# Four attention layers interleaved with mixture-of-experts and feed-forward blocks

A Trainium2 kernel in raw Bass, and a series of changes to it. Each change is traced through the code, then its result is given.

The kernel runs eight phases in `order`: a first normalisation, four attention layers, two expert blocks and one feed-forward block, over eight batches of 256 rows. Each attention phase is one numbered step list from `att_steps`; an engine walks it in order, with a straight prologue, a `Fori` over pairs of batches and straight ends. The sync engine moves data by DMA, including a round trip of the split q and k parts through `q_scr` and `k_scr` into `Qst` and `Kst`. The scalar, vector and gpsimd engines copy PSUM out, take row maxima, split fp32 values into bf16 parts and normalise. Counting semaphores order the engines and the DMAs, with `misc_filled` and `misc_drained` numbering each use of the shared PSUM bank `misc`, and with many buffers doubled by batch parity.

## The inputs

The reference program's inputs, by name, type and shape:

~~~text
x: float32 [8, 256, 128]
ctx_1024: float32 [8, 512, 128]
g_xattn: float32 [2]
g_ffn: float32 [2]
L0_xattn_Wq: float32 [128, 128]
L0_xattn_bq: float32 [128]
L0_xattn_Wk: float32 [128, 128]
L0_xattn_bk: float32 [128]
L0_xattn_Wv: float32 [128, 128]
L0_xattn_bv: float32 [128]
L0_xattn_Wo: float32 [128, 128]
L0_xattn_bo: float32 [128]
L0_ffn_gate_w: float32 [8, 128]
L0_ffn_gate_b: float32 [8]
L0_ffn_w1: float32 [8, 512, 128]
L0_ffn_b1: float32 [8, 512]
L0_ffn_w2: float32 [8, 128, 512]
L0_ffn_b2: float32 [8, 128]
L1_xattn_sa_wq: float32 [128, 128]
L1_xattn_sa_bq: float32 [128]
L1_xattn_sa_wk: float32 [128, 128]
L1_xattn_sa_bk: float32 [128]
L1_xattn_sa_wv: float32 [128, 128]
L1_xattn_sa_bv: float32 [128]
L1_xattn_ln1_g: float32 [128]
L1_xattn_ln1_b: float32 [128]
L1_xattn_ca_wq: float32 [128, 128]
L1_xattn_ca_bq: float32 [128]
L1_xattn_ca_wk: float32 [128, 128]
L1_xattn_ca_bk: float32 [128]
L1_xattn_ca_wv: float32 [128, 128]
L1_xattn_ca_bv: float32 [128]
L1_xattn_ln2_g: float32 [128]
L1_xattn_ln2_b: float32 [128]
L1_xattn_fc1_w: float32 [128, 512]
L1_xattn_fc1_b: float32 [512]
L1_xattn_fc2_w: float32 [512, 128]
L1_xattn_fc2_b: float32 [128]
L1_xattn_ln3_g: float32 [128]
L1_xattn_ln3_b: float32 [128]
L1_ffn_g1: float32 [128]
L1_ffn_g2: float32 [128]
L1_ffn_wq: float32 [128, 128]
L1_ffn_wk: float32 [128, 32]
L1_ffn_wv: float32 [128, 32]
L1_ffn_wo: float32 [128, 128]
L1_ffn_gate: float32 [128, 4]
L1_ffn_w1: float32 [4, 128, 384]
L1_ffn_w2: float32 [4, 384, 128]
L1_ffn_w3: float32 [4, 128, 384]
~~~

## The kernel

This version passes the check below. Parts that the changes do not touch are left out, as marked.

~~~python
from contextlib import ExitStack
import numpy as np
import concourse.bass as bass
import concourse.mybir as mybir
from concourse.alu_op_type import AluOpType as ALU
F32 = mybir.dt.float32
BF16 = mybir.dt.bfloat16
ACT = mybir.ActivationFunctionType
AX = mybir.AxisListType
P = 128
D = 128
B = 8
SQ = 256
QT = SQ // P
SC = 512
HEADS = 16
HD = D // HEADS
PARTS = 3
ROWS = PARTS * PARTS * HD
MROW = 96
KROWS = MROW + PARTS
GH = 4
NG = HEADS // GH
VW = 32
SCALE = float(HD) ** -0.5
RING = 8
BIG = -1.0e30
E0, H0 = 8, 512
E1, H1 = 4, 384
HF = 512
BLK = 512
NBLK = B * SQ // BLK
BT = BLK // P
EPS = 1e-5
EPS_RMS = 1.1920928955078125e-07
class Lin:
    def __init__(self, k, m=0):
        self.k, self.m = k, m
    def __add__(self, o):
        return Lin(self.k + o.k, self.m + o.m) if isinstance(o, Lin) else Lin(self.k + o, self.m)
    def __sub__(self, o):
        return self + (-o)
    def __mul__(self, c):
        return Lin(self.k * c, self.m * c)
    def half(self):
        return Lin(self.k // 2, self.m // 2)
    def odd(self):
        return self.k % 2
    def on(self, j):
        return self.k if j is None or self.m == 0 else j * self.m + self.k
class Att:
    def __init__(self, n, name, keys, own_kv, rope, wo, tail):
        self.n, self.name, self.keys, self.own_kv, self.rope, self.wo, self.tail = n, name, keys, own_kv, rope, wo, tail
        self.kt = keys // P
        self.slots = HEADS * self.kt * SQ // 1024
        self.hps = HEADS // self.slots
        self.gs = self.slots // NG
ATTS = [
    Att(0, "att0", SC, False, False, True, "gate"),
    Att(1, "att1", SQ, True, False, False, "affine"),
    Att(2, "att2", SC, False, False, False, "affine"),
    Att(3, "att3", SQ, True, True, True, "rms"),
]
SLOT0 = [sum(a.slots for a in ATTS[:n]) * B for n in range(4)]
IN0 = [sum((1 if a.own_kv else 2) for a in ATTS[:n]) * 16 * B // 2 for n in range(4)]
def att_steps(a, misc0):
    gs, sl = a.gs, a.slots
    segs = []
    count = [misc0]
    def number(steps, iters):
        uses = sum(s[3] for s in steps)
        out = []
        for kind, b, arg, use in steps:
            out.append((kind, b, arg, Lin(count[0], uses if iters else 0) if use else None))
            count[0] += use
        if iters:
            count[0] += uses * (iters - 1)
        segs.append((iters, out))
    def s_units(b, s, out, u):
        out.append(("S", b, (s, u), 0))
        if u == 1 and s % gs == gs - 1:
            out.append(("maxsplit", b, s // gs, 0))
    def project(b):
        return [("q", b, None, 1), ("k", b, None, 1)]
    def output(b):
        it = {6: [("ctx", b, 0, 1)], 7: [("ctx", b, 1, 1)], 15: [("nT", b, None, 1)]}
        if a.wo:
            it[8] = [("aT", b, None, 1)]
            it[11] = [("proj", b, None, 1)]
            it[14] = [("apply", b, None, 0)]
        else:
            it[8] = [("resid", b, None, 0)]
            it[12] = [("apply", b, None, 0)]
        return it
    def body(b, first, left):
        items = {p: [] for p in range(16)}
        def put(p, *steps):
            items[p] += list(steps)
        put(1, ("maxT", b, 1, 1))
        if left >= 2:
            put(2, ("q", b + 2, None, 1), ("qsplit", b + 2, None, 0))
            put(4, ("k", b + 2, None, 1), ("ksplit", b + 2, 0, 0))
            if a.kt > 2:
                put(9, ("ksplit", b + 2, 1, 0))
        put(5, ("maxT", b, 2, 1))
        if not first:
            for p, st in output(b - 1).items():
                put(p, *st)
            put(15, ("store", b - 1, None, 0))
        put(9, ("maxT", b, 3, 1))
        if left >= 1:
            put(10, ("v", b + 1, None, 1))
            put(13, ("maxT", b + 1, 0, 1))
        out = []
        if left >= 1:
            out.append(("loadqk", b + 1, None, 0))
        if not first:
            out.append(("loadres", b - 1, None, 0))
        for s in range(sl):
            out.append(("E", b, s, 0))
            t = s + 2 * gs
            lead = (b, t) if t < sl else (b + 1, t - sl)
            has = t < sl or left >= 1
            if has:
                s_units(*lead, out, 0)
            per = 16 // sl
            out += items[per * s]
            if s >= gs or not first:
                out.append(("AV", b if s >= gs else b - 1, ((s // gs - 1) % NG, s % gs), 0))
            if has:
                s_units(*lead, out, 1)
            if per == 2:
                out += items[per * s + 1]
        if left >= 3:
            out.append(("loadin", b + 3, None, 0))
        return out
    pre = [("loadin", Lin(b), None, 0) for b in range(2)]
    for b in range(2):
        pre += project(Lin(b)) + [("qsplit", Lin(b), None, 0), ("ksplit", Lin(b), 0, 0)]
        if a.kt > 2:
            pre.append(("ksplit", Lin(b), 1, 0))
        if b == 0:
            pre += [("loadqk", Lin(0), None, 0), ("v", Lin(0), None, 1), ("loadin", Lin(2), None, 0)]
            for s in range(2 * gs):
                for u in range(2):
                    s_units(Lin(0), s, pre, u)
    pre.append(("maxT", Lin(0), 0, 1))
    number(pre, None)
    number(body(Lin(0), True, 7), None)
    iters = (B - 4) // 2
# ... lines 151 to 160 left out
def program(nc, dram, outs):
    es = ExitStack()
    with es:
        def sb(name, shape, dt=F32):
            return es.enter_context(nc.sbuf_tensor(name, shape, dt))
        def sem(name):
            return es.enter_context(nc.semaphore(name))
        def scratch(name, shape, dt=F32):
            return nc.dram_tensor(name, shape, dt, kind="Internal").ap()
        T = B * SQ
# ... lines 171 to 175 left out
        RES = {"att0": ("x", "x1"), "att1": ("z", "y1"), "att2": ("y1", "y2"), "att3": ("z4", "u")}
        NEXT = {"att0": "moe0", "att1": "att2", "att2": "ffn", "att3": "moe1"}
        e_ps = es.enter_context(nc.psum_tensor("e_ps", [P, 2, 1024], F32))
        s_ps = es.enter_context(nc.psum_tensor("s_ps", [P, 2, 512], F32))
        av_ps = es.enter_context(nc.psum_tensor("av_ps", [P, 512], F32))
        misc = es.enter_context(nc.psum_tensor("misc", [P, 512], F32))
# ... lines 182 to 185 left out
        WI = {n: i for i, n in enumerate(("att0_q", "att0_k", "att0_v", "att0_o", "att1_q", "att1_k", "att1_v",
# ... lines 187 to 189 left out
        VI = {n: i for i, n in enumerate(("att0_bo", "att0_bv", "att1_bv", "att2_bv", "att1_g", "att1_b",
                                          "att2_g", "att2_b", "ffn_g", "ffn_b", "g1", "att3_g"))}
        cols = sb("cols", [P, 8])
        CI = {n: i for i, n in enumerate(("att0_q", "att0_k", "att1_q", "att1_k", "att2_q", "att2_k", "fc2_b"))}
# ... lines 194 to 196 left out
        GI = {"att0": 0, "ffn": 1, "moe0": 2, "moe1": 3}
# ... lines 198 to 225 left out
        OT = sb("OT", [P, 2, NG, SQ])
# ... lines 227 to 306 left out
        y_filled = sem("y_filled")
        y_ready = sem("y_ready")
        plan = []
        misc_at = 0
        stored_at = 0
        fstat_at = fnorm_at = fload_at = 0
        hid_at = mask_at = ga_at = gate_at = yb_at = 0
        order = ["norm0", "att0", "moe0", "att1", "att2", "ffn", "att3", "moe1"]
        atts = {a.name: a for a in ATTS}
        for name in order:
            ph = {"name": name, "misc": misc_at, "stored": stored_at}
            if name in atts:
                ph["att"] = atts[name]
                ph["segs"], misc_at = att_steps(atts[name], misc_at)
                stored_at += 2 * 16 * B // 2
            else:
                ph.update(fstat=fstat_at, fnorm=fnorm_at, fload=fload_at, hid=hid_at, mask=mask_at,
                          ga=ga_at, gate=gate_at, y=yb_at)
                misc_at += NBLK * {"norm0": 1, "moe0": 4, "ffn": 2, "moe1": 3}[name]
                stored_at += 16 * NBLK // 2 * {"norm0": 1, "moe0": 3, "ffn": 3, "moe1": 1}[name]
                fload_at += 16 * NBLK // 2 * {"norm0": 1, "moe0": 2, "ffn": 3, "moe1": 3}[name]
                fstat_at += NBLK * {"norm0": 1, "moe0": 1, "ffn": 3, "moe1": 0}[name]
                fnorm_at += NBLK * {"norm0": 1, "moe0": 1, "ffn": 1, "moe1": 0}[name]
# ... lines 330 to 335 left out
        FF = {
# ... lines 337 to 343 left out
        CONSTS = 16 * 6
        WEIGHTS = 16 * (16 + 11)
        WEIGHTS2 = WEIGHTS + 16 * 5
        STORED0 = [next(p["stored"] for p in plan if p["name"] == a.name) for a in ATTS]
        V_USE = {}
        for ph in plan:
            if "att" in ph:
                for iters, steps in ph["segs"]:
                    for st in steps:
                        if st[0] == "v":
                            V_USE[(ph["name"], st[1].k, st[1].m)] = st[3]
        def v_made(a, b):
            if (a.name, b.k, b.m) in V_USE:
                return V_USE[(a.name, b.k, b.m)] + 1
            base = V_USE[(a.name, 2, 2)]
            return Lin(base.k + (b.k - 2) * (base.m // 2) + 1, base.m if b.m else 0)
        def tail_misc(ph, i):
            return FF_ORDER[ph["name"]].index(("nT", i))
        block = es.enter_context(nc.Block())
        def batch_no(a, b):
            return b + B * a.n
        def group_no(a, b, g):
            return (b + B * a.n) * NG + g
        def slot_no(a, b, s):
            return b * a.slots + (SLOT0[a.n] + s)
        def in_count(a, b):
            per = 16 if a.own_kv else 32
            return b.half() * per + (IN0[a.n] + per)
        def value(eng, c, j):
            return c.on(j) if j is None or c.m == 0 else eng.snap(c.on(j))
        def run_att(eng, ph, step_fn):
            for iters, steps in ph["segs"]:
                if iters:
                    with eng.Fori(0, iters) as j:
                        for st in steps:
                            step_fn(ph["att"], st[0], st[1], st[2], st[3], j)
                else:
                    for st in steps:
                        step_fn(ph["att"], st[0], st[1], st[2], st[3], None)
        @block.sync
        def _(sp):
            n_const = [0]
            def const(dst, src):
                sp.dma_start(dst, src).then_inc(const_loaded, 16)
                n_const[0] += 1
            def weight(dst, src):
                sp.dma_start(dst, src).then_inc(weights_loaded, 16)
            const(ident[:, :], dram["ident"])
            const(mask_f[:, :, :], dram["masks"])
            const(gates[:, 0:2], dram["g_xattn"].partition_broadcast(P))
            const(gates[:, 2:4], dram["g_ffn"].partition_broadcast(P))
            const(cols[:, :], dram["cols"])
            const(sel_f[:, :, :], dram["sel"])
            assert n_const[0] * 16 == CONSTS
            count_regs = [sp.alloc_register(f"count{i}") for i in range(2)]
            def early(c, j, i):
                if j is None or c.m == 0:
                    return c.k
                sp.reg_mov(count_regs[i], c.on(j))
                return count_regs[i]
            def load_block(ph, i):
                name, f = ph["name"], FF[ph["name"]]
                par = i % 2
                if i >= 2:
                    sp.wait_ge(out_stored[par], ph["stored"] + 16 * f["stores"] * (i // 2))
                if name != "norm0":
                    sp.dma_start(fin[:, par, :], feat[name][:, i * BLK:(i + 1) * BLK]).then_inc(f_loaded[par], 16)
                blk = slice(i * BLK, (i + 1) * BLK)
                for dst, src in {"norm0": [(fres, "x")], "moe0": [(fres, "x1")], "ffn": [(fres, "y2"), (fres2, "x2")],
                                 "moe1": [(fres, "u"), (fres2, "x3")]}[name]:
                    sp.dma_start(dst[:, par, :, :], rows[src][blk, :].rearrange("(t p) d -> p t d", p=P)) \
                        .then_inc(f_loaded[par], 16)
            def store_block(ph, i):
                name, f, par = ph["name"], FF[ph["name"]], i % 2
                blk = slice(i * BLK, (i + 1) * BLK)
                if f["norm"]:
                    sp.wait_ge(misc_drained, ph["misc"] + tail_misc(ph, i) + 1)
                    nxt = {"norm0": "att0", "moe0": "att1", "ffn": "att3"}[name]
                    sp.dma_start(feat[nxt][:, blk], fT[:, :]).then_inc(out_stored[par], 16)
                else:
                    sp.wait_ge(y_ready, ph["y"] + i + 1)
                    sp.wait_ge(f_norm, 3 * NBLK + i + 1)
                for src, dst in {"norm0": [], "moe0": [(ft1, "x2"), (ft2, "z")], "ffn": [(ft2, "x3"), (ft3, "z4")],
                                 "moe1": [(ft1, "out")]}[name]:
                    sp.dma_start(rows[dst][blk, :].rearrange("(t p) d -> p t d", p=P), src[:, :, :]) \
                        .then_inc(out_stored[par], 16)
            def att_step(a, kind, b, arg, m, j):
                n = batch_no(a, b)
                par = b.odd()
                if kind == "loadin":
                    at = value(sp, b, j)
                    if b.m or b.k >= 2:
                        sp.wait_ge(misc_filled, v_made(a, b - 2).on(j))
                    src = feat[a.name].rearrange("p (b c) -> b p c", c=SQ)
                    sp.dma_start(inT[:, par, :], src[at]).then_inc(in_loaded[par], 16)
                    if not a.own_kv:
                        sp.dma_start(ctxT[:, par, :], dram["ctxT"][at]).then_inc(in_loaded[par], 16)
                elif kind == "qsplit":
                    before = early(n.half() * 96, j, 0)
                    sp.wait_ge(q_split, (n + 1).on(j))
                    if n.m or n.k >= 2:
                        sp.wait_ge(qk_loaded[par], before)
                    sp.dma_start(q_scr[par].rearrange("t p c -> p t c"), qp[:, :, :]).then_inc(q_stored[par], 16)
                elif kind == "ksplit" and arg == a.kt // 2 - 1:
                    sp.wait_ge(k_split, (n + 1).on(j))
                    dst = k_scr[par].rearrange("t p c -> p t c")[:, :, 0:a.keys]
                    sp.dma_start(dst[:, 0:3, :], kp[:, :, 0:a.keys]).then_inc(k_stored[par], 16)
                    sp.dma_start(dst[:, 3:5, :], kp[:, 0:2, 0:a.keys]).then_inc(k_stored[par], 16)
                elif kind == "loadqk":
                    stored_q = early((n.half() + 1) * 16, j, 0)
                    stored_k = early((n.half() + 1) * 32, j, 1)
                    if b.m or b.k >= 2:
                        used = value(sp, slot_no(a, b - 1, 0), j)
                        sp.wait_ge(e_filled, used)
                    sp.wait_ge(q_stored[par], stored_q)
                    q_src = q_scr[par].rearrange("t (d h) c -> (t d) h c", h=HEADS)
                    k_src = k_scr[par].rearrange("t (d h) c -> (t d) h c", h=HEADS)
                    w = PARTS * HD
                    for r in range(PARTS):
                        sp.dma_start(Qst[w * r:w * r + w, par, :, :], q_src).then_inc(qk_loaded[par], 16)
                    sp.wait_ge(k_stored[par], stored_k)
                    for r in range(PARTS):
                        sp.dma_start(Kst[w * r:w * r + w, par, :, 0:a.keys],
                                     k_src[HD * r:HD * r + w, :, 0:a.keys]).then_inc(qk_loaded[par], 16)
                elif kind == "maxT":
                    sp.wait_ge(misc_drained, (m + 1).on(j))
                    sp.dma_start(Qst[MROW:MROW + PARTS, par, GH * arg:GH * arg + GH, :], mrow[:, arg % 2, :]) \
                        .then_inc(rows_landed[arg % 2], 16)
                elif kind == "loadres":
                    src = rows[RES[a.name][0]].rearrange("(b t p) d -> b p t d", p=P, t=QT)
                    sp.dma_start(res[:, par, :, :], src[b.on(j)]).then_inc(res_loaded[par], 16)
                elif kind == "nT":
                    at = value(sp, b, j)
                    sp.wait_ge(misc_drained, (m + 1).on(j))
                    dst = rows[RES[a.name][1]].rearrange("(b t p) d -> b p t d", p=P, t=QT)
                    own = newres if a.tail != "affine" else normed
                    sp.dma_start(dst[at], own[:, par, :, :]).then_inc(out_stored[par], 16)
                    dst = feat[NEXT[a.name]].rearrange("p (b c) -> b p c", c=SQ)
                    sp.dma_start(dst[at], nT[:, :]).then_inc(out_stored[par], 16)
            for ph in plan:
                if ph["stored"]:
                    sp.wait_ge(out_stored[0], ph["stored"])
                    sp.wait_ge(out_stored[1], ph["stored"])
                if ph["name"] == "norm0":
                    load_block(ph, 0)
# ... lines 489 to 515 left out
                else:
                    load_block(ph, 0)
                    load_block(ph, 1)
                    for i in range(NBLK):
                        store_block(ph, i)
                        if i + 2 < NBLK:
                            load_block(ph, i + 2)
            sp.wait_ge(out_stored[0], plan[-1]["stored"] + 16 * NBLK // 2)
            sp.wait_ge(out_stored[1], plan[-1]["stored"] + 16 * NBLK // 2)
        @block.gpsimd
        def _(po):
            for tile, value in ((Kst[64:P, :, :, :], 0.0), (Qst[64:P, :, :, :], 0.0), (nhalf[:, :], -0.5),
                                (Vx[:, :, :, :, :], 0.0), (epss[:, 0, :], EPS), (epss[:, 1, :], EPS_RMS), (zero8, 0.0)):
                po.memset(tile, value)
                po.drain()
            po.memset(Kst[MROW:P, :, :, :], 1.0)
            po.drain()
            po.memset(Vx[:, :, :, :, HD:HD + 1], 1.0).then_inc(zeroed, 1)
            def split(src, parts, r, c0, c1, sem_in, count, j):
                po.drain()
                po.wait_ge(sem_in, count)
                po.tensor_tensor(r[:, c0:c1], src[:, c0:c1], parts[:, 0, c0:c1], ALU.subtract)
                po.drain()
                po.tensor_copy(parts[:, 1, c0:c1], r[:, c0:c1])
                po.drain()
                return po.tensor_tensor(parts[:, 2, c0:c1], r[:, c0:c1], parts[:, 1, c0:c1], ALU.subtract)
            def att_step(a, kind, b, arg, m, j):
# ... lines 543 to 549 left out
                elif kind == "maxsplit":
                    g = group_no(a, b, arg)
                    po.drain()
                    po.wait_ge(s_drained, (slot_no(a, b, (arg + 1) * a.gs) * 2).on(j))
                    if g.m or g.k >= 4:
                        po.wait_ge(rows_landed[arg % 2], (g.half() * 16 - 16).on(j))
                    src = nmax[:, arg, :, :]
                    r3 = mres[:, 0, :].rearrange("p (a b) -> p a b", a=QT)
                    r4 = mres[:, 1, :].rearrange("p (a b) -> p a b", a=QT)
                    dst = mparts[:, arg, :, :, :]
                    po.tensor_tensor(dst[:, :, 0, :], src, zero8, ALU.add)
                    po.drain()
                    po.tensor_tensor(r3, src, dst[:, :, 0, :], ALU.subtract)
                    po.drain()
                    po.tensor_copy(dst[:, :, 1, :], r3)
                    po.drain()
                    po.tensor_tensor(dst[:, :, 2, :], r3, dst[:, :, 1, :], ALU.subtract).then_inc(max_split, 1)
                elif kind in ("resid", "proj"):
                    po.drain()
                    po.wait_ge(stats_ready, (n + 1).on(j))
                    rsqrt(QT, 2 if a.tail == "rms" else 1).then_inc(rstd_ready, 1)
            def rsqrt(t, how):
                if how == 2:
                    po.tensor_tensor(rin[:, 0:t], mv[:, 0:t, 0], mv[:, 0:t, 0], ALU.mult)
                    po.drain()
                    po.tensor_tensor(rin[:, 0:t], rin[:, 0:t], mv[:, 0:t, 1], ALU.add)
                    po.drain()
                    po.tensor_tensor(rin[:, 0:t], rin[:, 0:t], epss[:, 1, 0:t], ALU.add)
                else:
                    po.tensor_tensor(rin[:, 0:t], mv[:, 0:t, 1], epss[:, 0, 0:t], ALU.add)
                po.drain()
                return po.tensor_tensor(rstd[:, 0:t], rin[:, 0:t], nhalf[:, 0:t], ALU.pow)
            for ph in plan:
                if "att" in ph:
                    run_att(po, ph, att_step)
                else:
                    f = FF[ph["name"]]
                    for i in range(NBLK):
                        for s in range(f["stats"]):
                            po.drain()
                            po.wait_ge(f_stats, ph["fstat"] + i * f["stats"] + s + 1)
                            rms = ph["name"] == "ffn" and s == 2
                            rsqrt(BT, 2 if rms else 1).then_inc(f_rstd, 1)
        @block.scalar
        def _(act):
            act.wait_ge(const_loaded, CONSTS)
            act.activation(tg[:, :], gates[:, :], ACT.Tanh)
            act.activation(maskb[:, :, :], mask_f[:, :, :], ACT.Copy)
            act.activation(sel_b[:, :, :], sel_f[:, :, :], ACT.Copy)
            act.activation(identb[:, :], ident[:, :], ACT.Copy)
            act.activation(qbias[:, :], cols[:, :], ACT.Copy, scale=SCALE).then_inc(consts_made, 1)
            act.wait_ge(consts_made, 1)
            act.wait_ge(weights_loaded, WEIGHTS)
            def att_step(a, kind, b, arg, m, j):
# ... lines 604 to 613 left out
                elif kind == "AV" and arg[1] == a.gs - 1:
                    act.wait_ge(av_filled, (group_no(a, b, arg[0]) + 1).on(j))
                    act.activation(OT[:, par, arg[0], :], av_ps[:, 0:SQ], ACT.Copy).then_inc(av_drained, 1)
                elif kind == "q" and not a.rope:
                    act.wait_ge(misc_filled, (m + 1).on(j))
                    if n.m or n.k >= 1:
                        act.wait_ge(q_stored[1 - par], ((n + 1).half() * 16).on(j))
                    c = CI[a.name + "_q"]
                    act.activation(qf[:, :], misc[:, 0:SQ], ACT.Identity, bias=qbias[:, c:c + 1], scale=SCALE)
# ... lines 623 to 626 left out
                elif kind == "k" and not a.rope:
                    act.wait_ge(misc_filled, (m + 1).on(j))
                    if n.m or n.k >= 1:
                        act.wait_ge(k_stored[1 - par], ((n + 1).half() * 32).on(j))
                    c = CI[a.name + "_k"]
                    act.activation(kf[:, 0:a.keys], misc[:, 0:a.keys], ACT.Identity, bias=cols[:, c:c + 1])
                    act.activation(kp[:, 0, 0:a.keys], misc[:, 0:a.keys], ACT.Identity, bias=cols[:, c:c + 1]) \
                        .then_inc(k_ready, 1)
                    act.wait_ge(k_ready, (n + 1).on(j))
                    act.sem_inc(misc_drained, 1)
                elif kind == "aT":
                    act.wait_ge(misc_filled, (m + 1).on(j))
                    act.activation(aT[:, :], misc[:, 0:SQ], ACT.Copy).then_inc(misc_drained, 1)
                elif kind == "nT":
                    act.wait_ge(misc_filled, (m + 1).on(j))
                    act.wait_ge(out_stored[1 - par], ((b + 1).half() * 32 + STORED0[a.n]).on(j))
                    act.activation(nT[:, :], misc[:, 0:SQ], ACT.Copy).then_inc(misc_drained, 1)
            def ff_block(ph):
                name, f = ph["name"], FF[ph["name"]]
                for kind, i in FF_STEPS[name]:
                    if kind == "nT":
                        act.wait_ge(misc_filled, ph["misc"] + FF_ORDER[name].index((kind, i)) + 1)
                        act.wait_ge(out_stored[1 - i % 2], ph["stored"] + 16 * f["stores"] * ((i + 1) // 2))
                        act.activation(fT[:, :], misc[:, :], ACT.Copy).then_inc(misc_drained, 1)
                    elif kind == "choose" and name == "moe1":
                        act.wait_ge(exp_in, i + 1)
                        act.activation(lg3[:, :, 0:E1], lg2[:, :, 0:E1], ACT.Exp).then_inc(exp_out, 1)
                    elif kind == "y":
                        act.wait_ge(y_filled, ph["y"] + i + 1)
                        if i:
                            act.wait_ge(misc_filled, ph["misc"] + FF_ORDER[name].index(("back", i - 1)) + 1)
                        bias = cols[:, CI["fc2_b"]:CI["fc2_b"] + 1] if name == "ffn" else 0.0
                        act.activation(ysb[:, :], av_ps[:, :], ACT.Identity, bias=bias).then_inc(y_ready, 1)
                    elif isinstance(kind, tuple) and kind[0] == "h":
                        e, t = kind[1:]
                        c = i * f["hid"] + e * f["tiles"] + t
                        act.wait_ge(hid_filled, ph["hid"] + c + 1)
                        if name == "ffn":
                            if c >= 8:
                                act.wait_ge(gated_used, ph["hid"] + c - 7)
                            act.activation(hid[:, c % 8, :], hid_ps[:, c % 4, :], ACT.Relu,
                                           bias=fc1b[:, t:t + 1]).then_inc(hid_ready, 1)
# ... lines 669 to 684 left out
        def _(ve):
            ve.wait_ge(zeroed, 1)
            ve.wait_ge(consts_made, 1)
            def stats_of(src, t):
                ve.drain()
                for i in range(t):
                    ve.bn_stats(stats[:, i, :], src[:, i, :])
                ve.drain()
                for i in range(t):
                    last = ve.bn_aggr(mv[:, i, :], stats[:, i, :])
                return last
            def apply_norm(dst, src, t, rms=False):
                for i in range(t):
                    if rms:
                        last = ve.tensor_scalar(dst[:, i, :], src[:, i, :], rstd[:, i:i + 1], None, ALU.mult)
                    else:
                        last = ve.tensor_scalar(dst[:, i, :], src[:, i, :], mv[:, i, 0:1], rstd[:, i:i + 1],
                                                ALU.subtract, ALU.mult)
                return last
            def over(v, t):
                return vecs[:, VI[v], :].unsqueeze(1).to_broadcast([P, t, D])
            def att_step(a, kind, b, arg, m, j):
                n = batch_no(a, b)
                par = b.odd()
                if kind == "S":
# ... lines 710 to 714 left out
                    if s % a.gs == 0 and u == 0 and (gn.m or gn.k >= 4):
                        ve.wait_ge(max_split, (gn - 3).on(j))
                    if a.kt == 4:
                        h = s
                        ve.tensor_reduce(nmax[:, g, u, h % GH:h % GH + 1], s_ps[:, u, :], AX.X, ALU.max,
                                         negate=True).then_inc(s_drained, 1)
                    else:
                        h = 2 * s + u
                        ve.tensor_reduce(nmax[:, g, :, h % GH:h % GH + 1],
                                         s_ps[:, u, :].rearrange("p (t k) -> p t k", t=QT), AX.X, ALU.max,
                                         negate=True).then_inc(s_drained, 1)
                elif kind == "maxT":
                    gn = group_no(a, b, arg)
                    ve.wait_ge(misc_filled, (m + 1).on(j))
                    if gn.m or gn.k >= 2:
                        ve.wait_ge(rows_landed[arg % 2], (gn.half() * 16).on(j))
                    ve.tensor_copy(mrow[:, arg % 2, :], misc[0:PARTS * GH, :].bitcast(BF16)[:, 0:SQ]) \
                        .then_inc(misc_drained, 1)
                elif kind in ("q", "k") and a.rope:
                    first = 0 if kind == "q" else 2
                    dst, parts, ready = (qf, qp, q_ready) if kind == "q" else (kf, kp, k_ready)
                    ve.drain()
                    ve.wait_ge(misc_filled, (m + 1).on(j))
                    stored, per = (q_stored, 16) if kind == "q" else (k_stored, 32)
                    ve.wait_ge(stored[1 - par], ((n + 1).half() * per).on(j))
                    ve.tensor_tensor(rt[:, 0, :], misc[:, 0:SQ], ropes[:, first, :], ALU.mult)
                    ve.tensor_tensor(rt[:, 1, :], misc[:, SQ:2 * SQ], ropes[:, first + 1, :], ALU.mult) \
                        .then_inc(misc_drained, 1)
                    ve.drain()
                    ve.tensor_tensor(dst[:, 0:SQ], rt[:, 0, :], rt[:, 1, :], ALU.add)
                    ve.drain()
                    ve.tensor_copy(parts[:, 0, 0:SQ], dst[:, 0:SQ]).then_inc(ready, 1)
                elif kind == "v":
                    ve.wait_ge(misc_filled, (m + 1).on(j))
                    if n.m or n.k >= 2:
                        ve.wait_ge(av_filled, group_no(a, b - 1, 0).on(j))
                    dst = Vx[:, par, 0:a.kt, :, 0:HD]
                    src = misc[:, 0:a.kt * D].rearrange("p (t h d) -> p t h d", t=a.kt, h=HEADS)
                    for t in range(a.kt):
                        if a.rope:
                            last = ve.tensor_copy(dst[:, t], src[:, t])
                        else:
                            bv = vecs[:, VI[a.name + "_bv"], :].rearrange("p (h d) -> p h d", h=HEADS)
                            last = ve.tensor_tensor(dst[:, t], src[:, t], bv, ALU.add)
                    last.then_inc(misc_drained, 1)
                elif kind == "ctx":
                    ve.drain()
                    ve.wait_ge(misc_filled, (m + 1).on(j))
                    src = misc[:, :].rearrange("p (h c) -> p h c", c=VW)
                    ve.reciprocal(rden[:, :].unsqueeze(2), src[:, :, HD:HD + 1])
                    ve.drain()
                    ve.tensor_tensor(att[:, arg, :].rearrange("p (h d) -> p h d", h=HEADS), src[:, :, 0:HD],
                                     rden[:, :].unsqueeze(2).to_broadcast([P, HEADS, HD]), ALU.mult) \
                        .then_inc(misc_drained, 1)
                elif kind in ("resid", "proj"):
                    ve.drain()
                    ve.wait_ge(res_loaded[par], ((n.half() + 1) * 16).on(j))
                    ve.wait_ge(out_stored[par], (b.half() * 32 + STORED0[a.n]).on(j))
                    new, old = newres[:, par, :, :], res[:, par, :, :]
                    if kind == "resid":
                        ve.tensor_tensor(new, old, att[:, :, :], ALU.add)
                    else:
                        ve.wait_ge(misc_filled, (m + 1).on(j))
                        src = misc[:, 0:SQ].rearrange("p (t d) -> p t d", t=QT)
                        if a.tail == "gate":
                            t3 = tmp[:, 0:SQ].rearrange("p (t d) -> p t d", t=QT)
                            ve.tensor_tensor(t3, src, over("att0_bo", QT), ALU.add).then_inc(misc_drained, 1)
                            ve.drain()
                            ve.scalar_tensor_tensor(out=new, in0=t3, scalar=tg[:, GI["att0"]:GI["att0"] + 1],
                                                    in1=old, op0=ALU.mult, op1=ALU.add)
                        else:
                            ve.tensor_tensor(new, src, old, ALU.add).then_inc(misc_drained, 1)
                    stats_of(newres[:, par, :, :], QT).then_inc(stats_ready, 1)
                elif kind == "apply":
                    ve.drain()
                    ve.wait_ge(rstd_ready, (n + 1).on(j))
                    dst = normed[:, par, :, :]
                    if a.tail == "gate":
                        apply_norm(dst, newres[:, par, :, :], QT).then_inc(norm_ready, 1)
                    else:
# ... lines 795 to 800 left out
                        else:
                            ve.tensor_tensor(t4, t3, over(a.name + "_g", QT), ALU.mult)
                            ve.drain()
                            ve.tensor_tensor(dst, t4, over(a.name + "_b", QT), ALU.add).then_inc(norm_ready, 1)
            def one_hot(dst, src, e, top):
                bc = [P, BT, e]
# ... lines 807 to 817 left out
            def ff_block(ph):
                name, f = ph["name"], FF[ph["name"]]
                for kind, i in FF_STEPS[name]:
# ... lines 821 to 824 left out
                    if kind == "norm":
                        ve.wait_ge(f_loaded[par], loaded)
                        stats_of(fres[:, par, :, :], BT).then_inc(f_stats, 1)
                        ve.wait_ge(f_rstd, ph["fstat"] + i + 1)
                        if i:
                            ve.wait_ge(misc_filled, ph["misc"] + i)
                        apply_norm(ft3, fres[:, par, :, :], BT).then_inc(f_norm, 1)
                    elif kind == "gate":
                        ve.wait_ge(misc_filled, idx + 1)
                        e = f["experts"]
                        src = misc[:, 0:BT * e].rearrange("p (t e) -> p t e", e=e)
                        ve.drain()
                        if name == "moe0":
                            ve.tensor_tensor(lg[:, :, :], src, gb0[:, :].unsqueeze(1).to_broadcast([P, BT, E0]),
                                             ALU.add).then_inc(misc_drained, 1)
                        else:
                            ve.tensor_copy(lg[:, :, 0:E1], src).then_inc(misc_drained, 1)
                    elif kind == "choose":
                        e = f["experts"]
# ... lines 844 to 875 left out
                    elif kind == "spread":
                        ve.wait_ge(misc_filled, idx + 1)
                        if i:
                            ve.wait_ge(mask_filled, ph["mask"] + i * f["experts"])
# ... lines 880 to 959 left out
            def take_misc(m, j):
                if m.m or m.k > 0:
                    pe.wait_ge(misc_drained, m.on(j))
# ... lines 963 to 1174 left out
    def tail(i):
        if name == "moe1":
            return [("back", i)]
        if name == "moe0":
            return [("back", i), ("tail2", i), ("nT", i)]
        return [("back", i), ("tail2", i), ("tail3", i), ("tail4", i), ("nT", i)]
    def gate(i):
        return [("gate", i), ("choose", i), ("spread", i)] if name != "ffn" else []
# ... lines 1183 to 1209 left out
FF_STEPS = {"norm0": ff_steps("norm0", 0, 0, 0), "moe0": ff_steps("moe0", E0, 4, 4), "ffn": ff_steps("ffn", 1, 4, 4),
            "moe1": ff_steps("moe1", E1, 3, 2)}
FF_ORDER = {n: [s for s in st if s[0] in ("nT", "gate", "spread", "back")] for n, st in FF_STEPS.items()}
def kernel(**inputs):
# ... lines 1214 to 1266 left out
    dram = {n: nc.dram_tensor(f"in_{n}", v.shape, mybir.dt.from_np(v.dtype), kind="ExternalInput").ap()
            for n, v in host.items()}
    out = nc.dram_tensor("out", (B * SQ, D), F32, kind="ExternalOutput").ap()
# ... lines 1270 to 1273 left out
~~~

## The check

Each version is built for the chip and then run in the instruction-level simulator with its race detector on. The run must end, and the outputs must be finite and agree with the reference within bounds. A version can fail by a data race (a PSUM bank conflict among them), a semaphore race, a deadlock, NaN or inf, wrong values, a read of memory that it has not written, or a refusal by the build. The simulator fills memory that was never written with NaN and refuses most reads of bytes that still belong to an earlier tile.

## Change 1, to the kernel above

~~~diff
--- before.py
+++ after.py
@@ -634,6 +634,13 @@
                         .then_inc(k_ready, 1)
                     act.wait_ge(k_ready, (n + 1).on(j))
                     act.sem_inc(misc_drained, 1)
+                elif kind == "maxT":
+                    gn = group_no(a, b, arg)
+                    act.wait_ge(misc_filled, (m + 1).on(j))
+                    if gn.m or gn.k >= 2:
+                        act.wait_ge(rows_landed[arg % 2], (gn.half() * 16).on(j))
+                    act.activation(mrow[:, arg % 2, :], misc[0:PARTS * GH, :].bitcast(BF16)[:, 0:SQ], ACT.Copy) \
+                        .then_inc(misc_drained, 1)
                 elif kind == "aT":
                     act.wait_ge(misc_filled, (m + 1).on(j))
                     act.activation(aT[:, :], misc[:, 0:SQ], ACT.Copy).then_inc(misc_drained, 1)
@@ -723,13 +730,6 @@
                         ve.tensor_reduce(nmax[:, g, :, h % GH:h % GH + 1],
                                          s_ps[:, u, :].rearrange("p (t k) -> p t k", t=QT), AX.X, ALU.max,
                                          negate=True).then_inc(s_drained, 1)
-                elif kind == "maxT":
-                    gn = group_no(a, b, arg)
-                    ve.wait_ge(misc_filled, (m + 1).on(j))
-                    if gn.m or gn.k >= 2:
-                        ve.wait_ge(rows_landed[arg % 2], (gn.half() * 16).on(j))
-                    ve.tensor_copy(mrow[:, arg % 2, :], misc[0:PARTS * GH, :].bitcast(BF16)[:, 0:SQ]) \
-                        .then_inc(misc_drained, 1)
                 elif kind in ("q", "k") and a.rope:
                     first = 0 if kind == "q" else 2
                     dst, parts, ready = (qf, qp, q_ready) if kind == "q" else (kf, kp, k_ready)
~~~

The maxT step, which copies the bf16 view of misc into mrow and increments misc_drained, moves from the vector engine's tensor_copy to a scalar-engine activation with ACT.Copy, with the same waits. Two things are to be checked: whether the scalar engine's in-order wait on misc_filled at maxT never depends on its own later steps, and whether rows_landed still protects each half of mrow from being overwritten early.

`ph["segs"]` holds one step list per phase, and `run_att` walks it in order. With `kt` 4 the prologue emits S slots 0 to 7, so groups 0 and 1 have their `maxsplit` there. The body completes group 2 at s = 3, group 3 at s = 7 and the next batch's group 0 at s = 11; `maxT` for them sits at positions 5, 9 and 13. With `kt` 2 they complete at s = 1, 3 and 5, against `maxT` at s = 2, 4 and 6. The fill itself is gated by `pe.wait_ge(misc_drained, m.on(j))`, that is, by the m earlier drains. What the scalar engine awaits at `maxT` therefore lies ahead of it in the list, and one `misc` use ends before the next begins.

The DMA that reads `mrow[:, arg % 2, :]` adds 16 to `rows_landed[arg % 2]`. Group gn has gn // 2 predecessors in its half: group 5 waits for 32, from groups 1 and 3. The DMA in turn waits for `misc_drained`, attached to the activation itself. Neither half is overwritten early.

Verdict: it passes the check.

Result: the version passed the check.

## Change 2, to the kernel above

This one passes the check and is taken as given; a later change starts from it.

~~~diff
--- before.py
+++ after.py
@@ -477,9 +477,9 @@
                     sp.wait_ge(misc_drained, (m + 1).on(j))
                     dst = rows[RES[a.name][1]].rearrange("(b t p) d -> b p t d", p=P, t=QT)
                     own = newres if a.tail != "affine" else normed
-                    sp.dma_start(dst[at], own[:, par, :, :]).then_inc(out_stored[par], 16)
+                    sp.dma_start(dst[b.on(j)], own[:, par, :, :]).then_inc(out_stored[par], 16)
                     dst = feat[NEXT[a.name]].rearrange("p (b c) -> b p c", c=SQ)
-                    sp.dma_start(dst[at], nT[:, :]).then_inc(out_stored[par], 16)
+                    sp.dma_start(dst[b.on(j)], nT[:, :]).then_inc(out_stored[par], 16)
             for ph in plan:
                 if ph["stored"]:
                     sp.wait_ge(out_stored[0], ph["stored"])
~~~

## Change 3, on top of change 2

~~~diff
--- before.py
+++ after.py
@@ -352,11 +352,16 @@
                     for st in steps:
                         if st[0] == "v":
                             V_USE[(ph["name"], st[1].k, st[1].m)] = st[3]
-        def v_made(a, b):
+        def av_misc(a, b):
             if (a.name, b.k, b.m) in V_USE:
-                return V_USE[(a.name, b.k, b.m)] + 1
+                return misc_filled, V_USE[(a.name, b.k, b.m)] + 1
+            iters = (B - 4) // 2
+            if b.m == 2:
+                base = V_USE[(a.name, 2, 2)] if (a.name, 2, 2) in V_USE else None
+                per = base.m
+                return misc_filled, Lin(base.k + (b.k - 2) * (per // 2) + 1, per)
             base = V_USE[(a.name, 2, 2)]
-            return Lin(base.k + (b.k - 2) * (base.m // 2) + 1, base.m if b.m else 0)
+            return misc_filled, Lin(base.k + (b.k - 2) * (base.m // 2) + 1)
         def tail_misc(ph, i):
             return FF_ORDER[ph["name"]].index(("nT", i))
         block = es.enter_context(nc.Block())
@@ -395,12 +400,6 @@
             const(cols[:, :], dram["cols"])
             const(sel_f[:, :, :], dram["sel"])
             assert n_const[0] * 16 == CONSTS
-            count_regs = [sp.alloc_register(f"count{i}") for i in range(2)]
-            def early(c, j, i):
-                if j is None or c.m == 0:
-                    return c.k
-                sp.reg_mov(count_regs[i], c.on(j))
-                return count_regs[i]
             def load_block(ph, i):
                 name, f = ph["name"], FF[ph["name"]]
                 par = i % 2
@@ -431,18 +430,16 @@
                 n = batch_no(a, b)
                 par = b.odd()
                 if kind == "loadin":
-                    at = value(sp, b, j)
                     if b.m or b.k >= 2:
-                        sp.wait_ge(misc_filled, v_made(a, b - 2).on(j))
+                        sp.wait_ge(av_misc(a, b - 2)[0], av_misc(a, b - 2)[1].on(j))
                     src = feat[a.name].rearrange("p (b c) -> b p c", c=SQ)
-                    sp.dma_start(inT[:, par, :], src[at]).then_inc(in_loaded[par], 16)
+                    sp.dma_start(inT[:, par, :], src[b.on(j)]).then_inc(in_loaded[par], 16)
                     if not a.own_kv:
-                        sp.dma_start(ctxT[:, par, :], dram["ctxT"][at]).then_inc(in_loaded[par], 16)
+                        sp.dma_start(ctxT[:, par, :], dram["ctxT"][b.on(j)]).then_inc(in_loaded[par], 16)
                 elif kind == "qsplit":
-                    before = early(n.half() * 96, j, 0)
                     sp.wait_ge(q_split, (n + 1).on(j))
                     if n.m or n.k >= 2:
-                        sp.wait_ge(qk_loaded[par], before)
+                        sp.wait_ge(qk_loaded[par], (n.half() * 96).on(j))
                     sp.dma_start(q_scr[par].rearrange("t p c -> p t c"), qp[:, :, :]).then_inc(q_stored[par], 16)
                 elif kind == "ksplit" and arg == a.kt // 2 - 1:
                     sp.wait_ge(k_split, (n + 1).on(j))
@@ -450,12 +447,13 @@
                     sp.dma_start(dst[:, 0:3, :], kp[:, :, 0:a.keys]).then_inc(k_stored[par], 16)
                     sp.dma_start(dst[:, 3:5, :], kp[:, 0:2, 0:a.keys]).then_inc(k_stored[par], 16)
                 elif kind == "loadqk":
-                    stored_q = early((n.half() + 1) * 16, j, 0)
-                    stored_k = early((n.half() + 1) * 32, j, 1)
+                    stored_q = value(sp, (n.half() + 1) * 16, j)
+                    stored_k = value(sp, (n.half() + 1) * 32, j)
                     if b.m or b.k >= 2:
                         used = value(sp, slot_no(a, b - 1, 0), j)
                         sp.wait_ge(e_filled, used)
                     sp.wait_ge(q_stored[par], stored_q)
+                    sp.wait_ge(k_stored[par], stored_k)
                     q_src = q_scr[par].rearrange("t (d h) c -> (t d) h c", h=HEADS)
                     k_src = k_scr[par].rearrange("t (d h) c -> (t d) h c", h=HEADS)
                     w = PARTS * HD
@@ -473,7 +471,6 @@
                     src = rows[RES[a.name][0]].rearrange("(b t p) d -> b p t d", p=P, t=QT)
                     sp.dma_start(res[:, par, :, :], src[b.on(j)]).then_inc(res_loaded[par], 16)
                 elif kind == "nT":
-                    at = value(sp, b, j)
                     sp.wait_ge(misc_drained, (m + 1).on(j))
                     dst = rows[RES[a.name][1]].rearrange("(b t p) d -> b p t d", p=P, t=QT)
                     own = newres if a.tail != "affine" else normed
~~~

The sync engine drops early and its count registers for direct expressions or value, av_misc replaces v_made, and loadqk gains a k_stored[par] wait before the Q loads. Two things are to be checked: whether the values that replace count_regs give the same thresholds and fit sp's registers, and whether av_misc yields for every batch the misc_filled count that frees inT and ctxT.

The expressions `n.half() * 96`, `(n.half() + 1) * 16` and `(n.half() + 1) * 32` are kept. `early` gave `c.k` or a register holding `c.on(j)`; `value` in `loadqk` gives the same integer or its snapshot, `qsplit` uses `.on(j)` directly, and `j` is fixed within a trip. Batch 0 of att0 still needs 16 and 32, one q store and two k stores. Per batch, the loop made three snapshots (`at` in `loadin`, `used`, `at` in `nT`) beside two fixed registers. Now it makes `stored_q`, `stored_k` and `used`, with none fixed. The added `k_stored` wait counts stores that sp issued at earlier `ksplit` steps, so it is met.

`v_made` and `av_misc` both return the tabled use plus 1. Off the table, both compute `base.k + (b.k - 2) * (base.m // 2) + 1`, with slope `base.m` for m = 2 and slope 0 for m = 0. Batch c has q and k in body c-2 or the prologue, and v after them; `loadin` of c+2 follows that v. The count still names the last projection from `inT` and `ctxT`.

Verdict: it passes the check.

Result: the version passed the check.

## Change 4, on top of change 3

~~~diff
--- before.py
+++ after.py
@@ -459,8 +459,6 @@
                     w = PARTS * HD
                     for r in range(PARTS):
                         sp.dma_start(Qst[w * r:w * r + w, par, :, :], q_src).then_inc(qk_loaded[par], 16)
-                    sp.wait_ge(k_stored[par], stored_k)
-                    for r in range(PARTS):
                         sp.dma_start(Kst[w * r:w * r + w, par, :, 0:a.keys],
                                      k_src[HD * r:HD * r + w, :, 0:a.keys]).then_inc(qk_loaded[par], 16)
                 elif kind == "maxT":
@@ -522,7 +520,7 @@
         @block.gpsimd
         def _(po):
             for tile, value in ((Kst[64:P, :, :, :], 0.0), (Qst[64:P, :, :, :], 0.0), (nhalf[:, :], -0.5),
-                                (Vx[:, :, :, :, :], 0.0), (epss[:, 0, :], EPS), (epss[:, 1, :], EPS_RMS), (zero8, 0.0)):
+                                (Vx[:, :, :, :, :], 0.0)):
                 po.memset(tile, value)
                 po.drain()
             po.memset(Kst[MROW:P, :, :, :], 1.0)
@@ -554,7 +552,7 @@
                     r3 = mres[:, 0, :].rearrange("p (a b) -> p a b", a=QT)
                     r4 = mres[:, 1, :].rearrange("p (a b) -> p a b", a=QT)
                     dst = mparts[:, arg, :, :, :]
-                    po.tensor_tensor(dst[:, :, 0, :], src, zero8, ALU.add)
+                    po.tensor_copy(dst[:, :, 0, :], src)
                     po.drain()
                     po.tensor_tensor(r3, src, dst[:, :, 0, :], ALU.subtract)
                     po.drain()
@@ -564,16 +562,17 @@
                 elif kind in ("resid", "proj"):
                     po.drain()
                     po.wait_ge(stats_ready, (n + 1).on(j))
-                    rsqrt(QT, 2 if a.tail == "rms" else 1).then_inc(rstd_ready, 1)
-            def rsqrt(t, how):
+                    rsqrt(QT, 2 if a.tail == "rms" else 1, EPS_RMS if a.tail == "rms" else EPS) \
+                        .then_inc(rstd_ready, 1)
+            def rsqrt(t, how, eps):
                 if how == 2:
                     po.tensor_tensor(rin[:, 0:t], mv[:, 0:t, 0], mv[:, 0:t, 0], ALU.mult)
                     po.drain()
                     po.tensor_tensor(rin[:, 0:t], rin[:, 0:t], mv[:, 0:t, 1], ALU.add)
                     po.drain()
-                    po.tensor_tensor(rin[:, 0:t], rin[:, 0:t], epss[:, 1, 0:t], ALU.add)
+                    po.tensor_scalar(rin[:, 0:t], rin[:, 0:t], eps, None, ALU.add)
                 else:
-                    po.tensor_tensor(rin[:, 0:t], mv[:, 0:t, 1], epss[:, 0, 0:t], ALU.add)
+                    po.tensor_scalar(rin[:, 0:t], mv[:, 0:t, 1], eps, None, ALU.add)
                 po.drain()
                 return po.tensor_tensor(rstd[:, 0:t], rin[:, 0:t], nhalf[:, 0:t], ALU.pow)
             for ph in plan:
@@ -586,7 +585,7 @@
                             po.drain()
                             po.wait_ge(f_stats, ph["fstat"] + i * f["stats"] + s + 1)
                             rms = ph["name"] == "ffn" and s == 2
-                            rsqrt(BT, 2 if rms else 1).then_inc(f_rstd, 1)
+                            rsqrt(BT, 2 if rms else 1, EPS_RMS if rms else EPS).then_inc(f_rstd, 1)
         @block.scalar
         def _(act):
             act.wait_ge(const_loaded, CONSTS)
~~~

The Qst and Kst loads share one loop without the second k_stored wait, and gpsimd replaces the epss and zero8 operands with immediates and a tensor_copy, dropping their memsets. Two things are to be checked: whether every Kst load still follows a wait on k_stored[par] for its batch, and whether no remaining instruction reads epss or zero8 now that nothing fills them.

`sp.wait_ge(k_stored[par], stored_k)` remains above the `r` loop, with `stored_k` equal to `(n.half() + 1) * 32`. Each batch issues two kp stores of 16: `dst[:, 0:3, :]` and `dst[:, 3:5, :]`. Batch 2 of att0 therefore asks for 64, the stores of batches 0 and 2. The next store on that parity, batch 4's, comes in a later body, so 64 is the full sum issued. sp runs in order, and all three `Kst` loads follow that wait.

`zero8` fed the first `tensor_tensor` of `maxsplit`, and the two `epss` slices fed the two adds in `rsqrt`. The first is now `po.tensor_copy(dst[:, :, 0, :], src)`, which rounds the same values into the same tile. The adds are now `po.tensor_scalar` with `eps` as an immediate. Both callers of `rsqrt` pass the third argument: `EPS_RMS` where `how` is 2 and `EPS` otherwise, matching what slots 1 and 0 of `epss` held. The three printed operands that needed the dropped memsets are gone, and the `po.drain()` lines between dependent instructions stay.

Verdict: it passes the check.

Result: the version passed the check.

## Change 5, to the kernel above

~~~diff
--- before.py
+++ after.py
@@ -438,7 +438,7 @@
                     sp.dma_start(inT[:, par, :], src[at]).then_inc(in_loaded[par], 16)
                     if not a.own_kv:
                         sp.dma_start(ctxT[:, par, :], dram["ctxT"][at]).then_inc(in_loaded[par], 16)
-                elif kind == "qsplit":
+                elif kind == "qstore":
                     before = early(n.half() * 96, j, 0)
                     sp.wait_ge(q_split, (n + 1).on(j))
                     if n.m or n.k >= 2:
~~~

The sync-engine branch that waits on q_split and stores qp into q_scr now matches the step kind qstore instead of qsplit. Two things are to be checked: whether att_steps emits a qstore step for every batch, and whether q_stored[par] reaches the counts that loadqk and the scalar engine's q step wait for.

In att0's prologue, batch 0 contributes `q`, `k`, `("qsplit", Lin(b), None, 0)`, the two `ksplit` steps and then `loadqk`. The body likewise puts `("qsplit", b + 2, None, 0)`. The name emitted is `qsplit`, while sp's branch now tests `kind == "qstore"`. For batch 0 the branch is never entered: `qp` is not stored into `q_scr[0]`, and `q_stored[0]` stays at 0.

sp still issues the kp stores at `ksplit` 1 and reaches `loadqk`. There `stored_q` is (0 + 1) * 16 = 16, and sp stops at `sp.wait_ge(q_stored[par], stored_q)`. The only increment of that semaphore is in sp's own skipped branch, so sp waits for a store it will never issue. The six loads behind the wait would bring `qk_loaded[0]` to 96; it stays at 0, and PE has no `Qst` or `Kst` for batch 0's scores. The scalar engine, at `q` of batch 1, stops on `misc_filled`, since PE is held at batch 0's scores, earlier in the list; behind that stands a wait for `q_stored[0]` to reach (2 // 2) * 16 = 16 as well. With no scores there is nothing for `s_drained` to count, so gpsimd's `maxsplit` stops too. Every engine is left parked.

Verdict: it deadlocks.

Result: the version deadlocked.

~~~text
DeadlockException: Deadlock detected!
simulate(): machine quiescent with 50 timeline(s) still parked — deadlock:
  core 0 I-10133: parked on DeviceAcquire { device: Engine { engine: PE, component: WAIT_STAGE }, role: OTHER, parts: DeviceParts { mask: 65535, mode: 0 } }
  core 0 I-10133: parked on SemWait { wait: SyncWait { sync_type: semaphore, id: 110, ant_name: Some("qk_loaded0"), wait_mode: sem_ge_imm, wait_value: Some(96), wait_reg: None }, receive_overhead_ns: 29 }
  core 0 I-10134: parked on DeviceAcquire { device: Engine { engine: PE, component: WAIT_STAGE }, role: OTHER, parts: DeviceParts { mask: 65535, mode: 0 } }
  core 0 I-10136: parked on DeviceAcquire { device: Engine { engine: PE, component: WAIT_STAGE }, role: OTHER, parts: DeviceParts { mask: 65535, mode: 0 } }
[cut]
~~~

## Change 6, on top of change 3

~~~diff
--- before.py
+++ after.py
@@ -310,7 +310,7 @@
         misc_at = 0
         stored_at = 0
         fstat_at = fnorm_at = fload_at = 0
-        hid_at = mask_at = ga_at = gate_at = yb_at = 0
+        hid_at = mask_at = gu_at = ga_at = gate_at = yb_at = 0
         order = ["norm0", "att0", "moe0", "att1", "att2", "ffn", "att3", "moe1"]
         atts = {a.name: a for a in ATTS}
         for name in order:
@@ -320,7 +320,7 @@
                 ph["segs"], misc_at = att_steps(atts[name], misc_at)
                 stored_at += 2 * 16 * B // 2
             else:
-                ph.update(fstat=fstat_at, fnorm=fnorm_at, fload=fload_at, hid=hid_at, mask=mask_at,
+                ph.update(fstat=fstat_at, fnorm=fnorm_at, fload=fload_at, hid=hid_at, mask=mask_at, gu=gu_at,
                           ga=ga_at, gate=gate_at, y=yb_at)
                 misc_at += NBLK * {"norm0": 1, "moe0": 4, "ffn": 2, "moe1": 3}[name]
                 stored_at += 16 * NBLK // 2 * {"norm0": 1, "moe0": 3, "ffn": 3, "moe1": 1}[name]
@@ -459,8 +459,6 @@
                     w = PARTS * HD
                     for r in range(PARTS):
                         sp.dma_start(Qst[w * r:w * r + w, par, :, :], q_src).then_inc(qk_loaded[par], 16)
-                    sp.wait_ge(k_stored[par], stored_k)
-                    for r in range(PARTS):
                         sp.dma_start(Kst[w * r:w * r + w, par, :, 0:a.keys],
                                      k_src[HD * r:HD * r + w, :, 0:a.keys]).then_inc(qk_loaded[par], 16)
                 elif kind == "maxT":
~~~

An offset gu_at is added to the phase bookkeeping, and loadqk issues its Qst and Kst loads in one loop, without the k_stored wait that stood between them. Two things are to be checked: whether every Kst load still follows a wait on k_stored[par] for its batch, and whether every reader of Qst or Kst waits for a qk_loaded[par] count that holds under the interleaved order.

In the version it starts from, `loadqk` holds two identical waits on `k_stored[par]`: one before the Q loads and one between the loops. Only the second goes. The first asks for `(n.half() + 1) * 32`, and a batch's two kp stores add 16 each, so batch 1 of att0 asks for 32 on parity 1 and gets exactly its own pair. sp is in order, so each `Kst` load in the merged loop follows that wait. `gu_at` only places a 0 under `gu` in the phase dictionary; the other offsets keep their updates.

A batch still issues three `Qst` and three `Kst` loads, 6 * 16 = 96 on `qk_loaded[par]`, the unit in `(n.half() * 96).on(j)`. The Trainium skill's page "DMA: Bandwidth & Descriptors" says completion is not first-in, first-out, and that a later DMA's early increments can fill an earlier one's count. Hence already in the race-free starting version no count below 96 shows that the Q loads have landed, and readers must rest on the full 96. That sum does not depend on the order within the six, so interleaving leaves it valid.

Verdict: it passes the check.

Result: the version passed the check.

## Change 7, to the kernel above

~~~diff
--- before.py
+++ after.py
@@ -395,12 +395,6 @@
             const(cols[:, :], dram["cols"])
             const(sel_f[:, :, :], dram["sel"])
             assert n_const[0] * 16 == CONSTS
-            count_regs = [sp.alloc_register(f"count{i}") for i in range(2)]
-            def early(c, j, i):
-                if j is None or c.m == 0:
-                    return c.k
-                sp.reg_mov(count_regs[i], c.on(j))
-                return count_regs[i]
             def load_block(ph, i):
                 name, f = ph["name"], FF[ph["name"]]
                 par = i % 2
@@ -439,7 +433,7 @@
                     if not a.own_kv:
                         sp.dma_start(ctxT[:, par, :], dram["ctxT"][at]).then_inc(in_loaded[par], 16)
                 elif kind == "qsplit":
-                    before = early(n.half() * 96, j, 0)
+                    before = value(sp, n.half() * 96, j)
                     sp.wait_ge(q_split, (n + 1).on(j))
                     if n.m or n.k >= 2:
                         sp.wait_ge(qk_loaded[par], before)
@@ -450,19 +444,18 @@
                     sp.dma_start(dst[:, 0:3, :], kp[:, :, 0:a.keys]).then_inc(k_stored[par], 16)
                     sp.dma_start(dst[:, 3:5, :], kp[:, 0:2, 0:a.keys]).then_inc(k_stored[par], 16)
                 elif kind == "loadqk":
-                    stored_q = early((n.half() + 1) * 16, j, 0)
-                    stored_k = early((n.half() + 1) * 32, j, 1)
+                    stored_q = value(sp, (n.half() + 1) * 16, j)
+                    stored_k = value(sp, (n.half() + 1) * 32, j)
                     if b.m or b.k >= 2:
                         used = value(sp, slot_no(a, b - 1, 0), j)
                         sp.wait_ge(e_filled, used)
                     sp.wait_ge(q_stored[par], stored_q)
+                    sp.wait_ge(k_stored[par], stored_k)
                     q_src = q_scr[par].rearrange("t (d h) c -> (t d) h c", h=HEADS)
                     k_src = k_scr[par].rearrange("t (d h) c -> (t d) h c", h=HEADS)
                     w = PARTS * HD
                     for r in range(PARTS):
                         sp.dma_start(Qst[w * r:w * r + w, par, :, :], q_src).then_inc(qk_loaded[par], 16)
-                    sp.wait_ge(k_stored[par], stored_k)
-                    for r in range(PARTS):
                         sp.dma_start(Kst[w * r:w * r + w, par, :, 0:a.keys],
                                      k_src[HD * r:HD * r + w, :, 0:a.keys]).then_inc(qk_loaded[par], 16)
                 elif kind == "maxT":
~~~

The sync engine's early helper and its two registers give way to value, and loadqk waits on k_stored[par] before a single loop that issues both Qst and Kst loads. Two things are to be checked: whether the snapped before, stored_q and stored_k keep the right thresholds within sp's registers, and whether the earlier k_stored[par] wait can always be met by stores sp has already issued.

`early` returned `c.k` when `j is None or c.m == 0`; `value` then returns `c.on(j)`, which is that same integer. Otherwise `early` moved `c.on(j)` into a fixed register, and `value` snapshots the same expression in the same trip. A batch index that advances by 2 per trip has a half that advances by 1, so `before`, `stored_q` and `stored_k` rise by 96, 16 and 32 per trip: six loads, one q store and two k stores. `before` dies in its own step. In `loadqk` three values are live, `stored_q`, `stored_k` and `used`, where two fixed registers and `used` were held. The thresholds are equal and the peak is no higher.

Batch c has its last `ksplit` in body c-2 or in the prologue, while `loadqk` of c opens body c-1, or follows batch 0's `ksplit` in the prologue. Both kp stores are thus ahead of the wait on sp, and they depend on no Q load of batch c. They add 32, the batch's share of `(n.half() + 1) * 32`, so the earlier wait is met, and the `Kst` loads stay behind it.

Verdict: it passes the check.

Result: the version passed the check.

## Change 8, on top of change 7

~~~diff
--- before.py
+++ after.py
@@ -450,7 +450,6 @@
                         used = value(sp, slot_no(a, b - 1, 0), j)
                         sp.wait_ge(e_filled, used)
                     sp.wait_ge(q_stored[par], stored_q)
-                    sp.wait_ge(k_stored[par], stored_k)
                     q_src = q_scr[par].rearrange("t (d h) c -> (t d) h c", h=HEADS)
                     k_src = k_scr[par].rearrange("t (d h) c -> (t d) h c", h=HEADS)
                     w = PARTS * HD
~~~

The wait on k_stored[par] is removed from loadqk, so the Qst and Kst loads follow only the e_filled and q_stored[par] waits. Two things are to be checked: whether both stores of kp into k_scr[par] are certain to have landed before the Kst loads read it, and whether those loads finish before a later ksplit step overwrites k_scr[par].

For batch 0 of att0, sp issues two kp stores at `ksplit` 1, into parts 0 to 2 and parts 3 to 4 of `k_scr[0]`, each adding 16 to `k_stored[0]`. `loadqk` follows. `b.k` is 0, so the `e_filled` wait is skipped. `sp.wait_ge(q_stored[par], stored_q)` asks for 16 from the qp store, issued before the kp stores and writing only `q_scr[0]`. `stored_k` is 32, and its wait is gone.

At r = 0 the first `Kst` load reads `k_src[0:24]`, parts 0 to 2: the bytes of the first kp store. That store spans 128 partitions on 16 engines; the load's 24 rows divide onto 12. The Trainium skill's page "DMA: Bandwidth & Descriptors" says sharing a queue does not order a read after an earlier DMA's write; only the completion semaphore does. Nothing has established any count on `k_stored[0]`.

The later overwrite is guarded: batch 2's `qsplit` waits for `qk_loaded[0]` at 96, all six loads, ahead of its `ksplit` store. The first read is not, so `Kst` can receive `k_scr` bytes that have yet to land.

Verdict: it fails with a data race.

Result: the version failed with a data race.

~~~text
RaceCondition: Single-core race (core 0)
READ(k_parts) without proper synchronization with prior op WRITE(k_parts) that updates k_stored0 to 16, but this READ only waited on k_stored0 >= 0. Both are SDMA packets (numbered per (queue, engine) ring, over the whole run, in the order their producers registered them): prior is packets on HWDGE queue of SP (qSPDynamicHW) engines 0,1,2,3,4,5,6,7,8,9,10,11,12,13,14,15 (#46 on engine 0); current is packets on HWDGE queue of SP (qSPDynamicHW) engines 0,1,2,3,4,5,6,7,8,9,10,11 (#49 on engine 0): the two DMAs spray these bytes over their engines differently (or the simulator does not know which  [cut]
[cut]
~~~
